# A change to a kernel

A Trainium2 kernel in raw Bass. Each change is traced through the code before it is run; then its result is given, and at the end why.

## The inputs

From the reference program:

~~~python
kernel_name = 'mk_sandwich_d1_jaxref_r4_12094c'
_drawn_inputs = setup_inputs
def setup_inputs(seed: int=0):
    np.random.seed(seed)
    _w = jnp.asarray
    def _L0_attn_setup():
        import jax, jax.numpy as jnp
        import numpy as np
        N_HEAD = 16
        HEAD_SIZE = 256
        EMBED = 256
        MULTI_HEAD_SIZE = HEAD_SIZE // N_HEAD
        B, S = (4, 512)
        key = jax.random.key(seed)
        k1, k2, k3, k4 = jax.random.split(key, 4)
        x = jax.random.normal(k1, (B, S, EMBED), dtype=jnp.float32)
        w_qkv = jax.random.normal(k2, (3 * HEAD_SIZE, EMBED), dtype=jnp.float32) * 0.02
        w_proj = jax.random.normal(k3, (EMBED, HEAD_SIZE), dtype=jnp.float32) * 0.02
        b_proj = jax.random.normal(k4, (EMBED,), dtype=jnp.float32) * 0.02
        return {'x': x, 'w_qkv': w_qkv, 'w_proj': w_proj, 'b_proj': b_proj}
    _L0_attn_in = _L0_attn_setup()
    def _L0_ffn_setup():
        import jax, jax.numpy as jnp
        import numpy as np
        E = 16
        F_C = 2.0
        D = 256
        I = 4 * D
        IS = 2 * D
        B, S = (4, 256)
        key = jax.random.key(seed)
        ks = jax.random.split(key, 8)
        w = 0.02
        return {'hidden_states': jax.random.normal(ks[0], (B, S, D), dtype=jnp.float32), 'gate_w': jax.random.normal(ks[1], (E, D), dtype=jnp.float32) * w, 'Wg': jax.random.normal(ks[2], (E, I, D), dtype=jnp.float32) * w, 'Wu': jax.random.normal(ks[3], (E, I, D), dtype=jnp.float32) * w, 'Wd': jax.random.normal(ks[4], (E, D, I), dtype=jnp.float32) * w, 'Sg': jax.random.normal(ks[5], (IS, D), dtype=jnp.float32) * w, 'Su': jax.random.normal(ks[6], (IS, D), dtype=jnp.float32) * w, 'Sd': jax.random.normal(ks[7], (D, IS), dtype=jnp.float32) * w}
    _L0_ffn_in = _L0_ffn_setup()
    _d = {'L0_attn_x': _L0_attn_in['x'], 'L0_attn_w_qkv': _L0_attn_in['w_qkv'], 'L0_attn_w_proj': _L0_attn_in['w_proj'], 'L0_attn_b_proj': _L0_attn_in['b_proj'], 'L0_ffn_gate_w': _L0_ffn_in['gate_w'], 'L0_ffn_Wg': _L0_ffn_in['Wg'], 'L0_ffn_Wu': _L0_ffn_in['Wu'], 'L0_ffn_Wd': _L0_ffn_in['Wd'], 'L0_ffn_Sg': _L0_ffn_in['Sg'], 'L0_ffn_Su': _L0_ffn_in['Su'], 'L0_ffn_Sd': _L0_ffn_in['Sd']}
    _x0 = _d['L0_attn_x']
    _d['L0_attn_x'] = jax.random.normal(jax.random.fold_in(jax.random.key(seed), 1), (8, 1024, 256), dtype=_x0.dtype)
    del _x0
    return _d
def setup_inputs(seed=0):
    import zlib
    import numpy as np
    out = dict(_drawn_inputs(seed))
    spreads = {}
    factors = {}
    for name, (base, spread) in spreads.items():
        noise = np.random.default_rng([zlib.crc32(name.encode()), seed]).standard_normal(out[name].shape)
        drawn = base * np.exp(spread * noise) if base else spread * noise
        out[name] = jnp.asarray(drawn.astype(out[name].dtype))
    for name, factor in factors.items():
        out[name] = (out[name] * factor).astype(out[name].dtype)
    return out
~~~

## The kernel

This version passes the check below. Parts that the changes do not touch are left out, as marked.

~~~python
import numpy as np
from contextlib import ExitStack
import concourse.bass as bass
from concourse import mybir
F32 = mybir.dt.float32
F32R = mybir.dt.float32r
BF16 = mybir.dt.bfloat16
I32 = mybir.dt.int32
ALU = mybir.AluOpType
ACT = mybir.ActivationFunctionType
AX = mybir.AxisListType
NB, S, D = 8, 1024, 256
T = NB * S
P = 128
E = 16
CAP = 2 * T // E
I_EXP, I_SH = 4 * D, 2 * D
KD = D // P
# ... lines 19 to 24 left out
def wait(eng, sem, value):
    if isinstance(value, int) and value <= 0:
        return
    eng.wait_ge(sem, value)
def mm3(pe, out, w_hi, w_lo, x_hi, x_lo, first, last):
    pe.matmul(out, w_hi, x_hi, start=first, stop=False)
    pe.matmul(out, w_hi, x_lo, start=False, stop=False)
    return pe.matmul(out, w_lo, x_hi, start=False, stop=last)
def layernorm_scale(v, part, mv, ve, y, shift, t, n):
    if part == 0:
        v.tensor_scalar(ve, mv[:, 0:n, 1], EPS, None, ALU.add)
        v.drain()
        v.tensor_scalar(y.bitcast(I32), ve.bitcast(I32), -0.5, 1597463007.0, ALU.mult, ALU.add)
        v.drain()
    for _ in range(1 + part):
        v.tensor_tensor(t, y, y, ALU.mult)
        v.drain()
        v.scalar_tensor_tensor(t, t, -0.5, ve, ALU.mult, ALU.mult)
        v.drain()
        last = v.scalar_tensor_tensor(y, t, 1.5, y, ALU.add, ALU.mult)
        v.drain()
    if part == 1:
        last = v.scalar_tensor_tensor(shift, mv[:, 0:n, 0], -1.0, y, ALU.mult, ALU.mult)
# ... lines 48 to 50 left out
def setup(nc, io, c):
    with ExitStack() as ctx:
# ... lines 53 to 55 left out
        ps = ctx.enter_context(nc.psum_tensor("ps_m", [P, KD, 512], F32))
        sem = lambda n: ctx.enter_context(nc.semaphore(n))
# ... lines 58 to 68 left out
        def _(g):
            g.memset(c.ident[:, :], 0.0)
            g.drain()
# ... lines 72 to 74 left out
        def _(pe):
            pe.wait_ge(s_ld["wq"], 16)
            pe.wait_ge(s_ld["wk"], 16)
            for m in range(KD):
                for k in range(KD):
                    i = pe.matmul(ps[:, m, 0:D], raw["wq"][:, k, m * P:(m + 1) * P], raw["wk"][:, k, :],
# ... lines 81 to 83 left out
        def _(a):
            a.wait_ge(s_m, 1)
            a.activation(mf[:, :, :], ps[:, :, 0:D], ACT.Copy, scale=0.25).then_inc(s_mf, 1)
        @blk.vector
        def _(v):
            for n, dst in (("wv", c.wv), ("wp", c.wp), ("m", c.m)):
# ... lines 90 to 96 left out
                v.drain()
                v.tensor_tensor(dst[1][:, :, :], src[:, :, :], dst[0][:, :, :].bitcast(F32), ALU.subtract)
def attention(nc, io, c):
    with ExitStack() as ctx:
# ... lines 101 to 125 left out
        sem = lambda n: ctx.enter_context(nc.semaphore(n))
# ... lines 127 to 368 left out
        def stats(v, src, n, part):
# ... lines 370 to 373 left out
            if part == 2:
                v.drain()
                for t in range(NT):
                    v.bn_aggr(mv[n][:, t, :], st[n][:, t, :])
                v.drain()
            return layernorm_scale(v, part - 2, mv[n], ve[:, :], rs[n][:, :], shift[n][:, :], tmp[:, :], NT)
        @blk.vector
        def _(v):
# ... lines 382 to 385 left out
            def body(R):
# ... lines 387 to 412 left out
                def gate_shift():
# ... lines 414 to 416 left out
                    v.drain()
                    v.tensor_tensor(SM[:, :, :], lg, gmax[:, :].unsqueeze(2).to_broadcast([P, NT, E]),
                                    ALU.subtract).then_inc(s_sm, 1)
                def gate_scores():
                    wait(v, s_sme, r - 1)
                    v.tensor_reduce(gsum[:, :], SM[:, :, :], AX.X, ALU.add)
                    v.drain()
                    v.reciprocal(gsum[:, :], gsum[:, :])
                    v.drain()
                    v.tensor_tensor(XNB[:, :, D:ROW], SM[:, :, :], gsum[:, :].unsqueeze(2).to_broadcast([P, NT, E]), ALU.mult)
                    v.drain()
                    v.tensor_copy(c.SC[:, :, bass.ds(2 * (r - 2), 2), :].rearrange("p j h e -> p h j e"),
# ... lines 429 to 435 left out
                def ln_y(part):
                    if part == 0:
                        v.drain()
# ... lines 439 to 459 left out
                for step in range(NT + 3 if R.attn else 0):
                    i0, i1, i3 = step, step - 1, step - 3
                    if i3 >= 0:
                        wait(v, s_oh, 8 * r + i3 + 1)
                        v.scalar_tensor_tensor(O[1][:, i3, :], psO[:, 0:D], rinv[:, i3:i3 + 1], O[0][:, i3, :].bitcast(F32),
                                               ALU.mult, ALU.subtract).then_inc(s_ol, 1)
# ... lines 466 to 475 left out
                            wait(v, s_pth, 2 * (8 * r + i1) + h + 1)
                            v.tensor_tensor(PT[1][:, i1 % 2, 4 * h:4 * h + 4, :],
                                            psPT[:, h * 512:(h + 1) * 512].rearrange("p (t c) -> p t c", t=4),
                                            PT[0][:, i1 % 2, 4 * h:4 * h + 4, :].bitcast(F32), ALU.subtract).then_inc(s_ptl, 1)
                    task(step, 1)
                    if step == 1 and R.gate:
                        gate_scores()
                if not R.attn:
                    if R.gate:
                        gate_scores()
                    if R.post:
                        for part in range(4):
                            ln_y(part)
                        for part in range(4):
                            ln_x1(part)
            rounds(v, body)
        @blk.gpsimd
        def _(g):
            def add_x(r):
                for h in range(2):
                    wait(g, s_yn, 2 * (r - 1) + h + 1)
                    x = X[:, (r - 1) % XS, 4 * h:4 * h + 4, :]
                    g.tensor_tensor(x, x, Y[:, 4 * h:4 * h + 4, :], ALU.add).then_inc(s_x1, 1)
            def body(R):
                r = R.r
                if R.post:
                    add_x(r)
            rounds(g, body)
SL = 32
NG = NU * E
SC_N = 4 * NG
CW = SC_N // GROUPS // 2
NBIT = 30
# ... lines 509 to 515 stand in the diff
        self.junk = sb("junk", [P, SC_N], BF16)
        self.cnt = sb("cnt", [P, 1])
        self.off, self.cand, self.BT = sb("off", [P, 1], I32), sb("cand", [P, 1], I32), sb("BT", [P, NBIT + 4], I32)
        self.same = sb("same", [P, P])
        self.mcol, self.mrow = sb("mcol", [P, P], I32), sb("mrow", [P, 1], I32)
        self.mcolf, self.mrowf = sb("mcolf", [P, P]), sb("mrowf", [P, 1])
        self.ones, self.incl, self.strict, self.identb = (sb(n, [P, P], BF16) for n in ("ones", "incl", "strict", "identb"))
        self.MT = sb("MT", [P, 2, SC_N], BF16)
        self.MK = sb("MK", [P, 4, 2, NG], BF16)
        self.RK = sb("RK", [P, 4, 2, NG])
        self.tot = [sb(f"tot{n}", [P, 2, NU, E]) for n in range(2)]
        self.PRE = sb("PRE", [P, 2, NG])
        self.digit = sb("digit", [P, SC_N], I32)
        self.LO, self.HI = (sb(n, [P, GROUPS, SC_N // GROUPS], BF16) for n in ("LO", "HI"))
        self.TV, self.TVi = sb("TV", [P, SC_N // GROUPS], BF16), sb("TVi", [P, SC_N // GROUPS], I32)
        self.pcol_i, self.pcol = sb("pcol_i", [P, 1], I32), sb("pcol", [P, 1])
        self.VI = sb("VI", [P, SL, CW], BF16)
        self.lo1 = sb("lo1", [P, 2, CW // GE, SL, GE], BF16)
        self.hi1 = sb("hi1", [P, SL, CW], BF16)
        self.val = sb("val", [P, 2, 2, SL, CW], BF16)
        self.vi, self.vu, self.vj = (sb(n, [P, 2, GE * SL], I32) for n in ("vi", "vu", "vj"))
        self.LS = sb("LS", [P, GROUPS, GE, SL], I32)
        self.s_const, self.s_sct, self.s_scv = sem("s_const"), sem("s_sct"), sem("s_scv")
        self.s_cnt, self.s_sum = sem("s_cnt"), sem("s_sum")
        self.s_mask, self.s_mt, self.s_mk = sem("s_mask"), sem("s_mt"), sem("s_mk")
        self.s_tot, self.s_totc, self.s_rank, self.s_rkc = sem("s_tot"), sem("s_totc"), sem("s_rank"), sem("s_rkc")
        self.s_dig, self.s_digc = sem("s_dig"), sem("s_digc")
        self.s_lo1, self.s_hi1 = sem("s_lo1"), sem("s_hi1")
        self.s_vp, self.s_vta, self.s_vtb = sem("s_vp"), sem("s_vta"), sem("s_vtb")
# ... lines 545 to 570 stand in the diff
                for f in table[s]:
                    f(eng)
    def pool(self, g):
        g.iota(self.mcol[:, :], [[1, P]], base=0, channel_multiplier=0)
        g.iota(self.mrow[:, :], [[0, 1]], base=0, channel_multiplier=1)
        g.iota(self.pcol_i[:, :], [[0, 1]], base=0, channel_multiplier=1)
        g.iota(self.TVi[:, :], [[NU, 4], [1, NU], [0, GE]], base=0, channel_multiplier=0)
        g.memset(self.ones[:, :], 1.0)
        for i in range(NBIT + 4):
            g.memset(self.BT[:, i:i + 1], 1 << (NBIT - 1 - i) if i < NBIT else 0)
        for v in range(SL):
            g.memset(self.VI[:, v, :], float(v))
        g.drain().then_inc(self.s_const, 1)
        for k in range(2 * GROUPS):
            if k >= 2:
                g.wait_ge(self.s_mul, 2 * (k - 1))
            g.wait_ge(self.s_hi1, 2 * k + 2)
            g.tensor_tensor(self.val[:, k % 2, 1, SL // 2:SL, :], self.hi1[:, SL // 2:SL, :], self.tile_numbers(k, SL // 2),
                            ALU.mult).then_inc(self.s_vtb, 1)
    def cols(self, k):
        return k // 2, slice(k % 2 * CW, (k % 2 + 1) * CW)
    def tile_numbers(self, k, n):
        return self.TV[:, self.cols(k)[1]].unsqueeze(1).to_broadcast([P, n, CW])
    def count(self, v, i):
        v.tensor_scalar(self.junk[:, :], self.SCT[:, :], self.cand[:, 0:1].bitcast(F32), 0.0, ALU.is_ge, ALU.add,
                        accum_out=self.cnt[:, 0:1]).then_inc(self.s_cnt, 1)
    def sum(self, pe, i):
        wait(pe, self.s_cnt, i + 1)
# ... lines 599 to 611 stand in the diff
        if not isinstance(s, int):
# ... lines 613 to 631 stand in the diff
    def p_sct(self, pe):
        for h in range(2):
            for j in range(4):
                i = pe.transpose(self.ps[:, h, j * P:(j + 1) * P], self.c.SC[:, j, 8 * h:8 * h + 8, :].rearrange("p u e -> p (u e)"),
                                 self.c.ident[:, :])
        i.then_inc(self.s_sct, 1)
    def a_sct(self, a):
        a.wait_ge(self.s_sct, 1)
        a.activation(self.SCT[:, :], self.ps[:, :, :].rearrange("p h c -> p (h c)"), ACT.Copy).then_inc(self.s_scv, 1)
    def v_const(self, v):
        v.wait_ge(self.s_const, 1)
        v.tensor_copy(self.mcolf[:, :], self.mcol[:, :])
        v.tensor_copy(self.mrowf[:, :], self.mrow[:, :])
        v.tensor_copy(self.pcol[:, :], self.pcol_i[:, :])
        v.tensor_copy(self.TV[:, :], self.TVi[:, :])
        v.tensor_copy(self.identb[:, :], self.c.ident[:, :])
        v.tensor_copy(self.cand[:, :], self.BT[:, 0:1])
        v.drain()
        v.tensor_scalar(self.incl[:, :], self.mcolf[:, :], self.mrowf[:, 0:1], None, ALU.is_ge)
        v.tensor_scalar(self.strict[:, :], self.mcolf[:, :], self.mrowf[:, 0:1], None, ALU.is_gt)
        v.tensor_scalar(self.mcol[:, :], self.mcol[:, :], E - 1, None, ALU.bitwise_and)
        v.tensor_scalar(self.mrow[:, :], self.mrow[:, :], E - 1, None, ALU.bitwise_and)
        v.drain()
        v.tensor_copy(self.mcolf[:, :], self.mcol[:, :])
        v.tensor_copy(self.mrowf[:, :], self.mrow[:, :])
        v.drain()
        v.tensor_scalar(self.same[:, :], self.mcolf[:, :], self.mrowf[:, 0:1], None, ALU.is_equal)
        v.wait_ge(self.s_scv, 1)
        v.drain()
    def v_masks(self, v):
        thr = self.cand[:, 0:1].bitcast(F32)
        v.tensor_scalar(self.MT[:, 0, :], self.SCT[:, :], thr, None, ALU.is_gt)
        v.tensor_scalar(self.MT[:, 1, :], self.SCT[:, :], thr, None, ALU.is_equal).then_inc(self.s_mask, 1)
    def p_masks(self, pe):
        pe.wait_ge(self.s_mask, 1)
        for k in range(2):
            out = self.ps[:, k, :].bitcast(BF16)
# ... lines 669 to 671 left out
    def a_mk(self, a):
        a.wait_ge(self.s_mt, 1)
        for k in range(2):
            for h in range(2):
                i = a.activation(self.MK[:, :, k, h * P:(h + 1) * P],
                                 self.ps[:, k, :].bitcast(BF16)[:, h * 512:(h + 1) * 512].rearrange("p (j q) -> p j q", j=4), ACT.Copy)
# ... lines 678 to 680 left out
    def p_tot(self, pe):
        pe.wait_ge(self.s_mk, 1)
        for j in range(4):
            i = pe.matmul(self.ps[:, 0, :], self.ones[:, :], self.mk(j), start=(j == 0), stop=(j == 3))
        i.then_inc(self.s_tot, 1)
    def a_tot(self, a):
        a.wait_ge(self.s_tot, 1)
        a.activation(self.tot[0][:, :, :, :].rearrange("p k u e -> p (k u e)"), self.ps[:, 0, :], ACT.Copy).then_inc(self.s_totc, 1)
    def p_rank(self, pe, js):
        for j in js:
            pe.wait_ge(self.s_totc, 1)
            if j >= 1:
                wait(pe, self.s_rkc, j - 1)
            for jj in range(4):
                i = pe.matmul(self.ps[:, (j + 1) % 2, :], (self.incl if jj < j else self.strict)[:, :], self.mk(jj),
                              start=(jj == 0), stop=(jj == 3))
            i.then_inc(self.s_rank, 1)
    def a_rank(self, a, js):
        for j in js:
            a.wait_ge(self.s_rank, j + 1)
            a.activation(self.RK[:, j, :, :].rearrange("p k n -> p (k n)"), self.ps[:, (j + 1) % 2, :], ACT.Copy).then_inc(self.s_rkc, 1)
    def v_prefix(self, v):
        v.wait_ge(self.s_totc, 1)
        cur, step = 0, 1
        while step < NU:
# ... lines 706 to 708 left out
            v.drain()
            cur, step = 1 - cur, 2 * step
        self.inc = self.tot[cur]
    def v_ahead(self, v):
# ... lines 713 to 715 left out
        v.drain()
        v.tensor_tensor(pre[:, 1, :, :], pre[:, 1, :, :], inc[:, 0, NU - 1:NU, :].to_broadcast([P, NU, E]), ALU.add)
        v.drain()
    def v_rank(self, v):
# ... lines 720 to 722 left out
        v.drain()
    def v_slot(self, v):
        for k in range(2):
            v.scalar_tensor_tensor(self.RK[:, :, k, :], self.RK[:, :, k, :], -4096.0, self.MK[:, :, k, :], ALU.add, ALU.mult)
        v.drain()
    def v_slot2(self, v):
        v.tensor_tensor(self.RK[:, :, 0, :], self.RK[:, :, 0, :], self.RK[:, :, 1, :], ALU.add)
        v.drain()
        v.tensor_scalar(self.SCT[:, :].bitcast(I32).rearrange("p (j n) -> p j n", j=4), self.RK[:, :, 0, :], 4096.0, None, ALU.add)
        v.drain()
    def v_digits(self, v):
        slot = self.SCT[:, :].bitcast(I32)
        v.tensor_scalar(self.digit[:, :], slot, 5, None, ALU.logical_shift_right)
        v.drain()
        v.tensor_scalar(slot, slot, SL - 1, None, ALU.bitwise_and).then_inc(self.s_dig, 1)
    def a_digits(self, a):
# ... lines 739 to 763 left out
    def v_valt(self, v, k):
        v.wait_ge(self.s_hi1, 2 * k + 2)
        v.tensor_tensor(self.val[:, k % 2, 1, 0:SL // 2, :], self.hi1[:, 0:SL // 2, :], self.tile_numbers(k, SL // 2),
                        ALU.mult).then_inc(self.s_vta, 1)
    def a_valp(self, a, k, h):
        a.wait_ge(self.s_hi1, 2 * k + h + 1)
        if h == 0:
            wait(a, self.s_mul, 2 * (k - 1))
        n = slice(h * SL // 2, (h + 1) * SL // 2)
        a.activation(self.val[:, k % 2, 0, n, :], self.hi1[:, n, :], ACT.Copy, scale=self.pcol[:, 0:1]).then_inc(self.s_vp, 1)
    def p_lists(self, pe, k, h):
        g = k // 2
        if h == 0:
            pe.wait_ge(self.s_lo1, 2 * k + 2)
            pe.wait_ge(self.s_vp, 2 * k + 2)
            pe.wait_ge(self.s_vta, k + 1)
            pe.wait_ge(self.s_vtb, k + 1)
            if k % 2 == 0:
                wait(pe, self.s_dec, g - 1)
        tiles = CW // GE
        for t in range(h * tiles // 2, (h + 1) * tiles // 2):
            cols = slice(t * GE, (t + 1) * GE)
            i = pe.matmul(self.ps[:, g % 2, 0:2 * SL * GE], self.lo1[:, k % 2, t, :, :].rearrange("p v e -> p (v e)"), self.val[:, k % 2, :, :, cols],
                          start=(k % 2 == 0 and t == 0), stop=(k % 2 == 1 and t == tiles - 1))
        i.then_inc(self.s_mul, 1)
    def a_dec(self, a, g):
        a.wait_ge(self.s_mul, 4 * (g + 1))
        wait(a, self.s_ls, g)
        a.activation(self.vi[:, :, :].rearrange("m a (e h) -> m a h e", e=GE),
                     self.ps[:, g % 2, 0:2 * SL * GE].rearrange("m (a h e) -> m a h e", a=2, e=GE), ACT.Copy).then_inc(self.s_dec, 1)
    def v_dec(self, v, g):
        v.wait_ge(self.s_dec, g + 1)
        u, j = self.vu[:, 0, :], self.vj[:, 0, :]
        v.tensor_scalar(u, self.vi[:, 1, :], NU - 1, None, ALU.bitwise_and)
        v.tensor_scalar(j, self.vi[:, 1, :], 4, None, ALU.logical_shift_right)
        v.drain()
        v.scalar_tensor_tensor(j, self.vi[:, 0, :], 4.0, j, ALU.mult, ALU.add)
# ... lines 801 to 807 stand in the diff
                         self.LS[e:e + GE * (SL - 1) + 1:GE, :, e, :]).then_inc(self.s_lst, 16)
        sp.wait_ge(self.s_lst, 16 * GE)
        sp.dma_start(self.c.IDX[:, :, :], self.io["LIST"].rearrange("e (p c) -> p e c", p=P)).then_inc(self.s_lst, 16)
        sp.wait_ge(self.s_lst, 16 * (GE + 1))
def mlp(nc, io, c, shared):
    NI = (I_SH if shared else I_EXP) // P
    N = NB if shared else E
    W_N = 1 if shared else 2
    SLOTS = NI + 2
    with ExitStack() as ctx:
        tag = "sh_" if shared else "ex_"
        sb = lambda n, s, d=F32: ctx.enter_context(nc.sbuf_tensor(tag + n, s, d))
        pair = lambda n, s: (sb(n + "_hi", s, F32R), sb(n + "_lo", s, F32R))
        wg = [pair(f"wg{i}", [P, KD, NI * P]) for i in range(W_N)]
        wu = [pair(f"wu{i}", [P, KD, NI * P]) for i in range(W_N)]
        wd = pair("wd", [P, NI, D])
        XT = [pair(f"XT{i}", [P, KD, 512]) for i in range(2)]
        GL, HF = sb("GL", [P, 2, 512]), sb("HF", [P, 2, 512])
        H = pair("H", [P, SLOTS, 512])
        OUT = sb("OUT", [P, 8, D])
        lists = None
        psG = ctx.enter_context(nc.psum_tensor(tag + "psG", [P, 2, 512], F32))
        psU = ctx.enter_context(nc.psum_tensor(tag + "psU", [P, 2, 512], F32))
        psX = ctx.enter_context(nc.psum_tensor(tag + "psXT", [P, 2, 512], F32))
        psD = ctx.enter_context(nc.psum_tensor(tag + "psD", [P, 2, 512], F32))
        sem = lambda n: ctx.enter_context(nc.semaphore(tag + n))
        s_up, s_gelu, s_mul, s_hhi, s_hlo = (sem(n) for n in ("s_up", "s_gelu", "s_mul", "s_hhi", "s_hlo"))
        s_dn, s_ev = sem("s_dn"), sem("s_ev")
        s_xt, s_xhi, s_xlo = sem("s_xt"), sem("s_xhi"), sem("s_xlo")
        s_raw = {n: sem("s_raw_" + n) for n in "gud"}
        s_whi = {n: sem("s_whi_" + n) for n in "gud"}
        s_wlo = {n: sem("s_wlo_" + n) for n in "gud"}
        EV0 = 2
        if shared:
# ... lines 842 to 844 left out
            lists = TopK(nc, io, c, sb, sem, psX)
            spare = lists.lo1[:, :, :, :, :].rearrange("p b t v e -> p (b t v e)").bitcast(F32)
            raw = {w: spare[:, i * NI * D:(i + 1) * NI * D] for i, w in enumerate("gud")}
        else:
            raw = {w: sb("raw_" + w, [P, NI * D])[:, :] for w in "gud"}
# ... lines 850 to 856 left out
        def slot(tb, it):
            return it if tb == 0 or it >= 2 else NI + it
        def units(body):
            def run(eng):
                if shared:
                    body(0, 0, False)
                    with eng.Fori(1, 4) as n:
                        body(n, 0, False)
                    for n in range(4, N):
                        body(n, 0, n == N - 1)
                    return
                for q in range(2):
                    body(q, q, False)
                with eng.Fori(1, N // 2 - 1) as r:
                    for q in range(2):
                        body(2 * r + q, q, False)
                for q in range(2):
                    body(N - 2 + q, q, q == 1)
            return run
        def schedule(n, q, last, step, down):
            for tb in range(2):
                h = 2 * n + tb
                for it in range(2, NI):
                    step(n, h, q, tb, it)
                if not (last and tb):
                    n2, q2, tb2 = (n, q, 1) if tb == 0 else (n + 1, 1 - q, 0)
                    for it in range(2):
                        step(n2, h + 1, q2, tb2, it)
                down(n, h, q, tb)
        @blk.tensor
        def _(pe):
            def turn(n, h, q, tb, dk):
                if tb == 0 and dk == 0:
                    wait(pe, s_ga[q], 128 * (n // 2 + 1) if isinstance(n, int) else 64 * (n + 2 - q))
                wait(pe, s_xlo, 2 * h + dk - 1)
                for t in range(4):
                    i = pe.transpose(psX[:, dk, t * P:(t + 1) * P], XG[q][:, 4 * tb + t, dk * P:(dk + 1) * P], c.ident[:, :])
                i.then_inc(s_xt, 1)
            def step(n, h, q, tb, it):
                s = NI * h + it
                if tb == 0 and (not shared or isinstance(n, int)):
                    if it % 2 == 0:
                        u = 0 if shared else n
                        quarter = it * 4 // NI if shared else it // 2
                        for w in "gu":
                            wait(pe, s_wlo[w], 4 * u + quarter + 1)
                    elif shared:
                        for w in "gu":
                            wait(pe, s_wlo[w], it + 1)
                if it == 0:
                    wait(pe, s_xlo, 2 * (h + 1))
                wait(pe, s_mul, s - 1)
                cols = slice(it * P, (it + 1) * P)
                for ps, w in ((psG, wg), (psU, wu)):
                    w_hi, w_lo = w[q % W_N]
# ... lines 912 to 917 stand in the diff
                    if not (isinstance(n2, int) and n2 >= N):
                        turn(n2, h + 1, q2, tb2, it - 3)
                if lists:
                    lists.pe_step(pe, s)
            def down(n, h, q, tb):
                wait(pe, s_hlo, NI * (h + 1))
                if tb == 0 and (not shared or isinstance(n, int)):
                    wait(pe, s_wlo["d"], 4 if shared else 4 * (n + 1))
                for t in range(4):
                    wait(pe, s_ev, EV0 + 4 * h + t - 1)
                    for it in range(NI):
                        z = slot(tb, it)
# ... lines 930 to 935 stand in the diff
            if shared:
                for w in "gud":
                    wait(pe, s_wlo[w], 4)
            for it in range(2):
# ... lines 940 to 946 stand in the diff
                cut = lambda t: t[:, quarter * a:(quarter + 1) * a, :]
                return cut(raw[w].rearrange("p (i n) -> p i n", n=D)), cut(wd[0]), cut(wd[1])
            a = NI * P // 4
            cut = lambda t: t[:, :, quarter * a:(quarter + 1) * a]
            hi, lo = (wg if w == "g" else wu)[q % W_N]
            return cut(raw[w].rearrange("p (k n) -> p k n", k=KD)), cut(hi), cut(lo)
        def w_hi(a, w, n, q, quarter):
            src, hi, _ = weight_part(w, q, quarter)
            if quarter == 0:
                wait(a, s_raw[w], 16 * (n + 1))
                if w == "d":
                    wait(a, s_dn, 8 * n)
                else:
                    wait(a, s_up, 2 * NI * (n - 1) if isinstance(n, int) else NI * 2 * (n - 1))
            a.activation(hi, src, ACT.Copy).then_inc(s_whi[w], 1)
        def w_lo(v, w, n, q, quarter):
            src, hi, lo = weight_part(w, q, quarter)
            wait(v, s_whi[w], 4 * n + quarter + 1)
            v.tensor_tensor(lo, src, hi.bitcast(F32), ALU.subtract).then_inc(s_wlo[w], 1)
        def weight_task(n, tb, it, last):
            if shared:
                return None
            if tb == 0:
                return ("d", 0, it - 2) if 2 <= it < 6 else None
            if last:
                return None
            return ("g", 1, it) if it < 4 else ("u", 1, it - 4)
        def x_part(h, tb, dk):
            src = XR[:, tb, dk, :] if shared else psX[:, dk, :]
            return src, XT[tb][0][:, dk, :], XT[tb][1][:, dk, :]
        def x_hi(a, n, h, tb, dk):
            src, hi, _ = x_part(h, tb, dk)
            if dk == 0:
                wait(a, s_up, NI * (h - 1))
# ... lines 981 to 990 left out
        def next_x(f, eng, n, h, tb, it):
            if it in XAT:
                n2, tb2 = (n, 1) if tb == 0 else (n + 1, 0)
                if not (isinstance(n2, int) and n2 >= N):
# ... lines 995 to 997 left out
        def _(a):
            a.sem_inc(s_ev, EV0)
            def part_hi(h, tb, it):
                wait(a, s_mul, NI * h + it + 1)
                if it == 2:
                    wait(a, s_dn, 4 * h)
                a.activation(H[0][:, slot(tb, it), :], HF[:, it % 2, :], ACT.Copy).then_inc(s_hhi, 1)
            def step(n, h, q, tb, it, last=False):
                s = NI * h + it
                wait(a, s_up, s + 1)
                wait(a, s_mul, s - 1)
                a.activation(GL[:, it % 2, :], psG[:, it % 2, :], ACT.Gelu).then_inc(s_gelu, 1)
                if it:
                    part_hi(h, tb, it - 1)
                elif not (isinstance(s, int) and s == 0):
                    part_hi(h - 1, 1 - tb, NI - 1)
                task = weight_task(n, tb, it, isinstance(n, int) and n == N - 1)
                if task:
                    w_hi(a, task[0], n + task[1], (q + task[1]) % 2, task[2])
                next_x(x_hi, a, n, h, tb, it)
                if lists:
                    lists.act_step(a, s)
            def down(n, h, q, tb):
                if isinstance(h, int) and h == 2 * N - 1:
                    part_hi(h, tb, NI - 1)
                for t in range(4):
                    z = 4 * tb + t
                    wait(a, s_dn, 4 * h + t + 1)
                    if t == 0:
                        if shared:
                            wait(a, s_st[tb], 16 * n)
                        elif tb == 0:
                            wait(a, s_tw, n + 1)
# ... lines 1031 to 1036 stand in the diff
            for dk in range(KD):
                x_hi(a, 0, 0, 0, dk)
            for it in range(2):
# ... lines 1040 to 1046 stand in the diff
                wait(v, s_hhi, NI * h + it + 1)
                v.tensor_tensor(H[1][:, slot(tb, it), :], HF[:, it % 2, :],
                                H[0][:, slot(tb, it), :].bitcast(F32), ALU.subtract).then_inc(s_hlo, 1)
            def scores_of(n, q):
                wait(v, s_ga[q], 128 * (n // 2 + 1) if isinstance(n, int) else 64 * (n + 2 - q))
                wait(v, s_ev, EV0 + 8 * (n - 1) if not (isinstance(n, int) and n < 2) else 0)
                v.tensor_copy(TW[q][:, :], XG[q][:, :, bass.ds(D + n, 1)].rearrange("p t o -> p (t o)")).then_inc(s_tw, 1)
            def step(n, h, q, tb, it):
                s = NI * h + it
                wait(v, s_gelu, s + 1)
                if not (isinstance(s, int) and s < 2):
                    wait(v, s_hlo, s - 1)
                v.tensor_tensor(HF[:, it % 2, :], psU[:, it % 2, :], GL[:, it % 2, :], ALU.mult).then_inc(s_mul, 1)
                if it:
                    part_lo(h, tb, it - 1)
                elif not (isinstance(s, int) and s == 0):
                    part_lo(h - 1, 1 - tb, NI - 1)
                task = weight_task(n, tb, it, isinstance(n, int) and n == N - 1)
                if task:
                    w_lo(v, task[0], n + task[1], (q + task[1]) % 2, task[2])
                got = next_x(x_lo, v, n, h, tb, it)
                if lists:
                    lists.vec_step(v, s)
                if got and not shared and it == XAT[1] and got[1] == 0:
                    scores_of(got[0], 1 - q)
# ... lines 1072 to 1077 stand in the diff
            for dk in range(KD):
                x_lo(v, 0, 0, 0, dk)
            if not shared:
                scores_of(0, 0)
            for it in range(2):
# ... lines 1083 to 1089 stand in the diff
                for w, name in (("g", "sg"), ("u", "su"), ("d", "sd")):
                    sp.dma_start(raw[w], io[name].rearrange("p a n -> p (a n)")).then_inc(s_raw[w], 16)
                def load(n, tb):
                    wait(sp, s_xlo, 2 * (2 * n + tb - 1))
                    sp.dma_start(XR[:, tb, :, :], io["XN2T"][n][:, :, tb * 512:(tb + 1) * 512]).then_inc(s_xr[tb], 16)
                def store(n, tb):
                    wait(sp, s_ev, EV0 + 4 * (2 * n + tb + 1))
                    sp.dma_start(io["ACC"].rearrange("(n h p j) d -> n h p (j d)", n=NB, h=2, p=P)[n][tb],
                                 OUT[:, 4 * tb:4 * tb + 4, :].rearrange("p j d -> p (j d)")).then_inc(s_st[tb], 16)
                for tb in range(2):
                    load(0, tb)
                def body(n, q, last):
                    for tb in range(2):
                        if not last:
                            load(n + 1, tb)
                        store(n, tb)
# ... lines 1106 to 1115 stand in the diff
                def load(w, name, n):
                    wait(sp, s_wlo[w], 4 * n)
                    wait(sp, s_whi[w], 4 * n)
                    sp.dma_start(raw[w], io[name].rearrange("e p a n -> e p (a n)")[n]).then_inc(s_raw[w], 16)
                load("g", "wg", 0)
                load("u", "wu", 0)
                load("d", "wd", 0)
                def body(n, q, last):
                    if not last:
                        load("g", "wg", n + 1)
                        load("u", "wu", n + 1)
                        load("d", "wd", n + 1)
                units(body)(sp)
            s_pass = sem("s_pass")
            @blk.gpsimd
            def _(g):
                def pass_wait(s, value):
                    wait(g, s, value)
                    g.sem_inc(s_pass, 1)
                def gather(n, q):
                    wait(g, s_xt, 4 * (n - 1))
                    wait(g, s_tw, n - 1)
                    if not (isinstance(n, int) and n < 2):
                        wait(g, s_sc[q], 64 * (n - q))
                    g.tensor_copy(GI[q][:, :], c.IDX[:, bass.ds(n, 1), :].rearrange("p o c -> p (o c)")).then_inc(s_gi, 1)
                    pass_wait(s_gi, n + 1)
                    for t in range(8):
                        g.indirect_dma_start(out=XG[q][:, t, :], out_offset=None, in_=io["XN"],
                                             in_offset=bass.IndirectOffsetOnAxis(ap=GI[q][:, t:t + 1], axis=0)).then_inc(s_ga[q], 16)
                def scatter(n, q, tb):
                    for t in range(4 * tb, 4 * tb + 4):
                        if t == 0:
                            wait(g, s_sc[1 - q], 64 * (n - q) + 128 * q)
                        pass_wait(s_ev, EV0 + 8 * n + t + 1)
                        g.indirect_dma_start(out=io["ACC"], out_offset=bass.IndirectOffsetOnAxis(ap=GI[q][:, t:t + 1], axis=0),
# ... lines 1151 to 1158 left out
                for q in range(2):
                    g.wait_ge(s_sc[q], 64 * N)
def output(nc, io, c):
    with ExitStack() as ctx:
# ... lines 1163 to 1169 left out
        sem = lambda n: ctx.enter_context(nc.semaphore(n))
# ... lines 1171 to 1198 left out
        def _(v):
            for b in range(NB):
# ... lines 1201 to 1205 left out
                v.drain()
                for t in range(NT):
                    v.bn_aggr(mv[b % 2][:, t, :], st[b % 2][:, t, :])
                v.drain()
# ... lines 1210 to 1227 left out
def build(nc, io, phases="abcde", taps=None):
    with ExitStack() as ctx:
# ... lines 1230 to 1233 left out
        c.IDX = sb("IDX", [P, E, CAP // P], I32)
# ... lines 1235 to 1247 left out
def layouts(i):
# ... lines 1249 to 1252 left out
    return {
# ... lines 1254 to 1257 left out
        "wg": etiles(a["L0_ffn_Wg"]), "wu": etiles(a["L0_ffn_Wu"]), "wd": etiles(a["L0_ffn_Wd"]),
        "sg": tiles(a["L0_ffn_Sg"].T), "su": tiles(a["L0_ffn_Su"].T), "sd": tiles(a["L0_ffn_Sd"].T),
    }
def kernel(**inputs):
    import concourse.bacc as bacc
    from concourse.bass_utils import run_bass_kernel_spmd as run
    arrays = {f"{n}_in": v for n, v in layouts(inputs).items()}
    nc = bacc.Bacc("TRN2", target_bir_lowering=False, num_devices=1)
    io = {n[:-3]: nc.dram_tensor(n, v.shape, mybir.dt.from_np(v.dtype), kind="ExternalInput").ap() for n, v in arrays.items()}
    io["out"] = nc.dram_tensor("out_dram", (T, D), F32, kind="ExternalOutput").ap()
    for n, shape, dt in (("XN", (T, ROW), F32), ("X1", (T, D), F32), ("XN2T", (NB, P, KD, S), F32), ("ACC", (T, D), F32),
                         ("LIST", (E, CAP), I32)):
        io[n] = nc.dram_tensor(n, shape, dt).ap()
    build(nc, io)
    r = run(nc, [arrays], core_ids=[0])
    return r.results[0]["out_dram"].reshape(NB, S, D)
~~~

## The check

Each version is built for the chip and then run in the instruction-level simulator with its race detector on. The run must end, and the outputs must be finite and agree with the reference within bounds. A version can fail by a data race, a semaphore race, a deadlock, NaN or inf, wrong values, a read of memory that it has not written, or a refusal by the build. The simulator fills memory that was never written with NaN and refuses most reads of bytes that still belong to an earlier tile. The race detector takes semaphore waits and drains, with what follows from them, as order. Queue order serves between TensorE's matmuls and transposes, except in the row-tile case below; on another engine it does not order a compute instruction's write after an earlier compute instruction's read, whatever the distance. It also counts as data races, when nothing orders them, two engines on one PSUM bank and 32-partition quadrant, reads included; two matmuls from different row tiles of one tiling mode into one bank and quadrant; and two Pool instructions in which different Q7 cores both read or both write the same 16 partitions, the cores being counted from each operand's start partition. A wait on an engine's compute instruction covers its earlier compute instructions. Most reads of SBUF or PSUM bytes last written under another tensor's name are refused, padding included.

## Change 1, to the kernel above

~~~diff
--- before.py
+++ after.py
@@ -509,7 +509,7 @@
 class TopK:
     FIRST_COUNT = 3
     MASKS = FIRST_COUNT + 31
-    CHUNKS = MASKS + 10
+    CHUNKS = MASKS + 7
     def __init__(self, nc, io, c, sb, sem, ps):
         self.io, self.c, self.ps = io, c, ps
         self.SCT = sb("SCT", [P, SC_N])
@@ -545,26 +545,28 @@
         self.s_mul, self.s_dec, self.s_ls = sem("s_lmul"), sem("s_dec"), sem("s_ls")
         self.s_lst = sem("s_lst")
         H = SL // 2
-        self.vec = {2: [self.v_const], self.MASKS: [self.v_masks],
-                    self.MASKS + 4: [self.v_prefix], self.MASKS + 5: [self.v_ahead], self.MASKS + 6: [self.v_rank],
-                    self.MASKS + 7: [self.v_slot], self.MASKS + 8: [self.v_slot2], self.MASKS + 9: [self.v_digits]}
-        self.act = {1: [self.a_sct], self.MASKS + 2: [self.a_mk], self.MASKS + 3: [self.a_tot, lambda a: self.a_rank(a, (0,))],
-                    self.MASKS + 4: [lambda a: self.a_rank(a, (1, 2))], self.MASKS + 5: [lambda a: self.a_rank(a, (3,))],
-                    self.MASKS + 9: [self.a_digits]}
-        self.pe = {1: [self.p_sct], self.MASKS + 1: [self.p_masks], self.MASKS + 3: [self.p_tot, lambda e: self.p_rank(e, (0,))],
-                   self.MASKS + 4: [lambda e: self.p_rank(e, (1, 2))], self.MASKS + 5: [lambda e: self.p_rank(e, (3,))]}
+        M = self.MASKS
+        self.vec = {2: [self.v_const], M - 0.5: [self.v_masks], M + 2: [self.v_prefix], M + 3: [self.v_ahead],
+                    M + 4: [self.v_rank], M + 5: [self.v_slot], M + 6: [self.v_slot2, self.v_digits]}
+        self.act = {1: [self.a_sct], M + 1: [self.a_mk], M + 2: [self.a_tot, lambda a: self.a_rank(a, (0,))],
+                    M + 3: [lambda a: self.a_rank(a, (1, 2))], M + 3.5: [lambda a: self.a_rank(a, (3,))],
+                    M + 6: [self.a_digits]}
+        self.pe = {1: [self.p_sct], M + 1: [self.p_masks], M + 2: [self.p_tot, lambda e: self.p_rank(e, (0,))],
+                   M + 3: [lambda e: self.p_rank(e, (1, 2))], M + 3.5: [lambda e: self.p_rank(e, (3,))]}
         put = lambda table, step, f: table.setdefault(step, []).append(f)
+        places = [x for s in range(self.CHUNKS, 4 * self.CHUNKS) for x in [s] + [s + 0.5] * (4 if s % 4 == 1 else 0)]
+        later = lambda place, n: sorted(set(x for x in places if x > place))[n - 1]
         for k in range(2 * GROUPS):
-            at = lambda piece: self.CHUNKS + (5 * k + piece) // 2
+            at = lambda piece: places[5 * k + piece]
             for h in range(2):
                 put(self.vec, at(h), lambda v, k=k, h=h: self.v_lo1(v, k, h))
                 put(self.vec, at(2 + h), lambda v, k=k, h=h: self.v_hi1(v, k, h))
-                put(self.act, at(3) + h, lambda a, k=k, h=h: self.a_valp(a, k, h))
-                put(self.pe, at(3) + 2 + h, lambda e, k=k, h=h: self.p_lists(e, k, h))
+                put(self.act, at(2 + h), lambda a, k=k, h=h: self.a_valp(a, k, h))
+                put(self.pe, later(at(4), 2 + h), lambda e, k=k, h=h: self.p_lists(e, k, h))
             put(self.vec, at(4), lambda v, k=k: self.v_valt(v, k))
             if k % 2:
-                put(self.act, at(3) + 4, lambda a, k=k: self.a_dec(a, k // 2))
-                put(self.vec, at(3) + 4, lambda v, k=k: self.v_dec(v, k // 2))
+                put(self.act, later(at(4), 4), lambda a, k=k: self.a_dec(a, k // 2))
+                put(self.vec, later(at(4), 4), lambda v, k=k: self.v_dec(v, k // 2))
     def run(self, table, eng, step, rest=False):
         for s in sorted(table):
             if (s > step) if rest else (s == step):
@@ -599,13 +601,10 @@
         pe.matmul(self.ps[:, 0, 0:1], self.same[:, :], self.cnt[:, 0:1], start=True, stop=True).then_inc(self.s_sum, 1)
     def update(self, v, i):
         wait(v, self.s_sum, i + 1)
-        v.tensor_scalar(self.off[:, :], self.ps[:, 0, 0:1], float(CAP), None, ALU.is_lt)
-        v.drain()
-        v.tensor_tensor(self.off[:, :], self.off[:, :], self.BT[:, bass.ds(i, 1)], ALU.mult)
-        v.drain()
-        v.tensor_tensor(self.cand[:, :], self.cand[:, :], self.off[:, :], ALU.bitwise_xor)
-        v.drain()
-        v.tensor_tensor(self.cand[:, :], self.cand[:, :], self.BT[:, bass.ds(i + 1, 1)], ALU.bitwise_or)
+        v.scalar_tensor_tensor(self.off[:, :], self.ps[:, 0, 0:1], float(CAP), self.BT[:, bass.ds(i, 1)], ALU.is_lt, ALU.mult)
+        v.drain()
+        v.scalar_tensor_tensor(self.cand[:, :], self.cand[:, :], self.BT[:, bass.ds(i + 1, 1)], self.off[:, :],
+                               ALU.bitwise_or, ALU.bitwise_xor)
         v.drain()
     def vec_step(self, v, s):
         first, n = self.FIRST_COUNT, self.MASKS
@@ -613,19 +612,17 @@
             self.update(v, s - first - 1)
             self.count(v, s - first)
             return
-        if first < s <= n:
+        if first < s < n:
             self.update(v, s - first - 1)
         if first <= s < n:
             self.count(v, s - first)
         self.run(self.vec, v, s)
+    def pe_middle(self, pe, s):
+        if not isinstance(s, int) or self.FIRST_COUNT < s - 1 < self.MASKS:
+            self.sum(pe, s - self.FIRST_COUNT - 2)
     def pe_step(self, pe, s):
-        first, n = self.FIRST_COUNT, self.MASKS
-        if not isinstance(s, int):
-            self.sum(pe, s - first - 1)
-            return
-        if first < s <= n:
-            self.sum(pe, s - first - 1)
-        self.run(self.pe, pe, s)
+        if isinstance(s, int):
+            self.run(self.pe, pe, s)
     def act_step(self, a, s):
         if isinstance(s, int):
             self.run(self.act, a, s)
@@ -801,7 +798,7 @@
         v.drain()
         v.scalar_tensor_tensor(self.LS[:, g, :, :].rearrange("m e h -> m (e h)"), u, 512.0, j, ALU.mult, ALU.add)
         v.drain().then_inc(self.s_ls, 1)
-    def sync(self, sp):
+    def store(self, sp):
         sp.wait_ge(self.s_ls, GROUPS)
         for e in range(GE):
             sp.dma_start(self.io["LIST"].rearrange("(g e) (l h) -> e l g h", e=GE, l=SL)[e],
@@ -912,6 +909,8 @@
                     for k in range(KD):
                         i = mm3(pe, ps[:, it % 2, :], w_hi[:, k, cols], w_lo[:, k, cols],
                                 XT[tb][0][:, k, :], XT[tb][1][:, k, :], k == 0, k == KD - 1)
+                    if lists and w is wg:
+                        lists.pe_middle(pe, s)
                 i.then_inc(s_up, 1)
                 if not shared and it in (3, 4):
                     n2, q2, tb2 = (n, q, 1) if tb == 0 else (n + 1, 1 - q, 0)
@@ -930,6 +929,8 @@
                         i = mm3(pe, psD[:, t % 2, 0:D], H[0][:, z, t * P:(t + 1) * P], H[1][:, z, t * P:(t + 1) * P],
                                 wd[0][:, it, :], wd[1][:, it, :], it == 0, it == NI - 1)
                     i.then_inc(s_dn, 1)
+                if lists and isinstance(h, int):
+                    lists.run(lists.pe, pe, NI * (h + 1) + 1.5)
             if not shared:
                 for dk in range(KD):
                     turn(0, 0, 0, 0, dk)
@@ -940,7 +941,7 @@
                 step(0, 0, 0, 0, it)
             units(lambda n, q, last: schedule(n, q, last, step, down))(pe)
             if lists:
-                lists.run(lists.pe, pe, 2 * NI * N - 1, True)
+                lists.run(lists.pe, pe, 2 * NI * N + 1.5, True)
         def weight_part(w, q, quarter):
             if w == "d":
                 a = NI // 4
@@ -1031,6 +1032,8 @@
                             wait(a, s_sc[1 - q], 64 * (n - q) + 128 * q)
                     scale = 1.0 if shared else TW[q][:, z:z + 1]
                     a.activation(OUT[:, z, :], psD[:, t % 2, 0:D], ACT.Copy, scale=scale).then_inc(s_ev, 1)
+                if lists and isinstance(h, int):
+                    lists.run(lists.act, a, NI * (h + 1) + 1.5)
             for w in "gud" if shared else "gu":
                 for quarter in range(4):
                     w_hi(a, w, 0, 0, quarter)
@@ -1040,7 +1043,7 @@
                 step(0, 0, 0, 0, it)
             units(lambda n, q, last: schedule(n, q, last, step, down))(a)
             if lists:
-                lists.run(lists.act, a, 2 * NI * N - 1, True)
+                lists.run(lists.act, a, 2 * NI * N + 1.5, True)
         @blk.vector
         def _(v):
             def part_lo(h, tb, it):
@@ -1072,6 +1075,8 @@
             def down(n, h, q, tb):
                 if isinstance(h, int) and h == 2 * N - 1:
                     part_lo(h, tb, NI - 1)
+                if lists and isinstance(h, int):
+                    lists.run(lists.vec, v, NI * (h + 1) + 1.5)
             for w in "gud" if shared else "gu":
                 for quarter in range(4):
                     w_lo(v, w, 0, 0, quarter)
@@ -1083,7 +1088,7 @@
                 step(0, 0, 0, 0, it)
             units(lambda n, q, last: schedule(n, q, last, step, down))(v)
             if lists:
-                lists.run(lists.vec, v, 2 * NI * N - 1, True)
+                lists.run(lists.vec, v, 2 * NI * N + 1.5, True)
         if shared:
             @blk.sync
             def _(sp):
@@ -1106,10 +1111,10 @@
                 units(body)(sp)
                 for tb in range(2):
                     sp.wait_ge(s_st[tb], 16 * N)
-                lists.sync(sp)
             @blk.gpsimd
             def _(g):
                 lists.pool(g)
+                lists.store(g)
         else:
             @blk.sync
             def _(sp):
~~~

### Trace

1. Diff in order.
- `CHUNKS = MASKS + 7`: 41 instead of 44.
- Tables `vec`, `act`, `pe` rebuilt with half-step keys such as `M - 0.5` and `M + 3.5`; chunk work is spread by `places` and `later`. Touches every TopK semaphore but `s_cnt`, `s_sum` and `s_lst`, and both banks of `ps` (`psX`).
- `update`: four vector instructions become two; touches `off`, `cand`, `BT` and `ps[:, 0, 0:1]`.
- `vec_step`: last update moves from s = 34 to s = 33.
- `pe_middle`: the sum moves between the G and U matmuls of the next step.
- `sync` becomes `store`, issued from gpsimd after `pool`.
- PE, ACT and vector `down` each gain `if lists and isinstance(h, int): lists.run(..., NI * (h + 1) + 1.5)`.
- Each final run uses threshold `2 * NI * N + 1.5`.

2. Constants: in the shared phase NI = 512 / 128 = 4, N = 8, s = 4h + it, MASKS M = 3 + 31 = 34. `units` emits `body(0)`, then `Fori(1, 4)`, then `range(4, 8)`. The bound is exclusive, since the Python range resumes at 4. So n = 1, 2, 3 are register values and give h = 2 to 7 as register expressions.

3. Search numbers. `count(i)` runs at s = i + 3: s = 3 gives count(0), s = 33 gives count(30). `pe_middle` accepts s with 3 < s - 1 < 34, i.e. s = 5 to 34, giving sum(0) to sum(29). `update(i)` at s = i + 4 runs for 0 to 29, the last at s = 33 in the loop. NBIT is 30, so bits 0 to 29 are all decided. The dropped update(30) used `BT[:, 30]`, which is 0. count(30) has no sum and no reader, so nothing hangs on it.

4. Does blocking `update(i)` on a sum from the next PE step make a cycle? Middle trip, i = 10: vector step 14 issues its `HF` multiply (`s_mul` becomes 15), then waits `s_sum` >= 11. PE step 15 waits `s_mul` >= 14 and reaches the middle. Where a down lies between, e.g. update(9) at step 13 and PE step 14, `down(2)` waits `s_hlo` >= 12. Those come from `part_lo(h - 1, ..., NI - 1)` in vector step 12, already issued. ACT's evacuations need `s_dn` and `s_ev` only, plus `s_up` and `s_mul` values already reached. Closed by the vector order: multiply and `part_lo` precede `lists.vec_step`.

5. Ordering of the shared scratch. sum(i+1) overwrites `ps[:, 0, 0:1]` after `s_cnt` >= i + 2, and that count follows update(i) and its drain. count(i+1) writes `cnt` after update(i) waited for sum(i), which read it. No race here.

6. Value of the fused update. Old: (cand ^ off) | BT[i+1]. New: (cand | BT[i+1]) ^ off, where off is 0 or BT[i]. The two bits differ, so the results agree. The is_lt-times-power-of-two product is exact in fp32. One operand is PSUM and the rest SBUF, which VectorE may read; a [P,1] int32 pointer scalar is readable at its own dtype, and in bit-vector mode it reaches the lane as raw bits, as the Trainium skill's page on DVE scalar operands and raw-bit mode says. Legal as far as can be read.

7. Who calls `v_masks`? Its only key is `M - 0.5` = 33.5. `run` selects by `s == step` unless `rest` is set. Vector callers:
- `vec_step` with integer s: s is a whole number, never 33.5.
- `down` with `NI * (h + 1) + 1.5`: 33.5 needs 4(h + 1) = 32, so h = 7.
- The final call with rest: keys above 2*4*8 + 1.5 = 65.5.

8. Is h = 7 a Python int? h = 2n + tb with n = 3, tb = 1, which is the last trip of `Fori(1, 4)`. There n is a register, `isinstance(h, int)` is false, and the call is not emitted. Emitted integer values are h = 0, 1 (keys 5.5, 9.5) and h = 8 to 15 (keys 37.5, 41.5, up to 65.5). Key 33.5 matches none.

9. Could another path catch it? Step 34 (n = 4, h = 8, it = 2) is integer and calls `self.run(self.vec, v, 34)`; the vec table has no key 34, and equality ignores 33.5. `rest=True` takes only keys above 65.5. So `v_masks` is never emitted, nor is its `.then_inc(self.s_mask, 1)`, the only increment of `s_mask` in the printed lines.

10. Consequence. PE step 35 (key M + 1) runs `p_masks`, whose first line is `pe.wait_ge(self.s_mask, 1)`. The value stays 0. PE stops after step 35's U matmuls. Vector and ACT run ahead only until `s_up` >= 37 at step 36, or ACT's `a_mk` wait on `s_mt` at step 35. Neither can release PE, and Pool waits for `s_hi1`.

11. Other half-step keys. 37.5 is h = 8, integer, so rank 3 runs after steps 36 and 37 in order. 41.5 and later chunk halves (45.5, 49.5 ...) come from s % 4 == 1 with h >= 9, all integers. Those placements are reachable; only 33.5 falls in the register loop.

12. Moved store. `store` waits `s_ls` >= GROUPS on gpsimd after the `pool` loop; sync now only waits for the ACC stores. `s_lst` waits use full totals of 16 per DMA. The move itself adds no cycle, and the store is never reached.

13. Weighing. The missing `v_masks` emission is certain on every schedule and stops PE at step 35, before the masks, ranks and lists. The search before it orders its accesses. A builder objection to the mixed-dtype `scalar_tensor_tensor` is only a small residual. The forecast is a hang on `s_mask`.

Verdict before the run: it deadlocks (chance of passing: 4 in 100).

### Result

The version deadlocked.

~~~text
DeadlockException: Deadlock detected!
simulate(): machine quiescent with 43 timeline(s) still parked — deadlock:
  core 0 I-6330: parked on SemWait { wait: SyncWait { sync_type: semaphore, id: 176, ant_name: Some("sh_s_mask"), wait_mode: sem_ge_imm, wait_value: Some(1), wait_reg: None }, receive_overhead_ns: 29 }
  core 0 I-7712: parked on SemWai
~~~

## Trying a fix

Steps 7 to 10 found it: I-6330 is parked for `sh_s_mask` >= 1, the wait in `p_masks`; I-7712's line is cut. Key 33.5 needs integer h = 7, a register there. The repair keys `v_masks` at M = 34, the first integer step after `update(29)`.

~~~diff
--- before.py
+++ after.py
@@ -547,5 +547,5 @@
         H = SL // 2
         M = self.MASKS
-        self.vec = {2: [self.v_const], M - 0.5: [self.v_masks], M + 2: [self.v_prefix], M + 3: [self.v_ahead],
+        self.vec = {2: [self.v_const], M: [self.v_masks], M + 2: [self.v_prefix], M + 3: [self.v_ahead],
                     M + 4: [self.v_rank], M + 5: [self.v_slot], M + 6: [self.v_slot2, self.v_digits]}
         self.act = {1: [self.a_sct], M + 1: [self.a_mk], M + 2: [self.a_tot, lambda a: self.a_rank(a, (0,))],
~~~

Vector step 34 is emitted with an integer s, so `v_masks` raises `s_mask` before PE's `p_masks` at step 35 needs it. Update 29 has read bank 0 and drained by then. The remaining half-step keys have integer h, and the last list work falls by step 63. The risk is in the compressed mask, rank and chunk schedule, which the deadlock hid, and in left-out waits; recounting the printed ones shows no cycle. Chance of passing: 85 in 100.

The patched version passed the check.

The pass confirms that `v_masks` is now emitted and that the list schedule behind it completes; the patched version was not run on a chip. The patch cures the fault and adds no wait. It gives up only the masks' place before step 34's multiply: they now follow it in `vec_step`. An explicit call at the top of vector step 34, before its multiply, would keep that place.

## Why change 1 failed

The rule is the code's own: `run` matches a key by equality, and a half-step key is served only by a `down` call that the `isinstance(h, int)` guard emits, or by the final `rest` call above its threshold. Before the change the masks had the integer key `self.MASKS`, served by `vec_step` right after the register loop. A chip would hang too, since no instruction increments the semaphore (not run).

The trace in hindsight. The forecast was right. Steps 7 to 9 decided it. Two side statements are false. Step 4: "ACT's evacuations need `s_dn` and `s_ev` only"; in the shared phase they wait for `s_dn` and `s_st[tb]`, and they increment `s_ev`. Step 10: "Vector and ACT run ahead only until `s_up` >= 37 at step 36"; the vector step waits for `s_gelu` >= 37, and of the two stops that the sentence names, ACT meets only the second, in `a_mk` at step 35. Neither changes the outcome. The patched version keeps the fused `update`, the moved sums and the store on gpsimd, so the doubt in step 6 about the builder and that instruction's values is settled for the build and the simulator, as is the absence of a cycle in step 4.

To carry over. When work is placed by step keys that are matched by equality, list for every new key the call that emits it, and check that this call does not fall in a hardware loop where the index is a register and an `isinstance` guard skips it.
